# A change to a kernel

A Trainium2 kernel in Tile for eight cores. Each change is traced through the code before it is run; then its result is given, and at the end why.

## The inputs

From the reference program:

~~~python
kernel_name = 'mk_adaln_d1_jaxref_r4_916952'
~~~

The reference program's inputs, by name, type and shape, before any split over the cores:

~~~text
L0_attn_x: bfloat16 [2, 2048, 256]
L0_attn_ln1_w: bfloat16 [256]
L0_attn_ln1_b: bfloat16 [256]
L0_attn_q_w: bfloat16 [64, 256]
L0_attn_q_b: bfloat16 [64]
L0_attn_k_w: bfloat16 [64, 256]
L0_attn_k_b: bfloat16 [64]
L0_attn_v_w: bfloat16 [256, 256]
L0_attn_v_b: bfloat16 [256]
L0_attn_o_w: bfloat16 [256, 256]
L0_attn_o_b: bfloat16 [256]
L0_attn_ln2_w: bfloat16 [256]
L0_attn_ln2_b: bfloat16 [256]
L0_attn_f1_w: bfloat16 [1024, 256]
L0_attn_f1_b: bfloat16 [1024]
L0_attn_f2_w: bfloat16 [256, 1024]
L0_attn_f2_b: bfloat16 [256]
L0_ffn_gate_w: bfloat16 [8, 256]
L0_ffn_w1: bfloat16 [8, 1024, 256]
L0_ffn_b1: bfloat16 [8, 1024]
L0_ffn_w2: bfloat16 [8, 256, 1024]
L0_ffn_b2: bfloat16 [8, 256]
L0_c: bfloat16 [2, 256]
L0_wmod: bfloat16 [256, 1536]
~~~

## The kernel

This version passes the check below.

~~~python
from contextlib import ExitStack
from concourse import bass, mybir
from concourse.libnrt import PhysicalAddress, get_dma_mask_from_physical, logical_to_physical_core_id
BF = mybir.dt.bfloat16
F16 = mybir.dt.float16
F32 = mybir.dt.float32
I32 = mybir.dt.int32
U32 = mybir.dt.uint32
ALU = mybir.AluOpType
ACT = mybir.ActivationFunctionType
ENG = mybir.EngineType
ALL = ("core_a", "core_b", "hbm")
SHARE = {
    "w1n": ("raw", 4), "f1n": ("raw", 4), "ys": ("raw", 4), "f2n": ("raw", 4), "w2n": ("raw", 4),
    "cT0": ("raw", 4), "cT1": ("raw", 4),
    "ho": ("ho", 1), "pre": ("ho", 1), "h": ("xe", 2), "x": ("xe", 2), "xe": ("xe", 2), "x1": ("x1", 1), "xf": ("x1", 1),
    "fw": ("hs", 2), "hs": ("hs", 2), "w1T": ("pe", 2), "w2T": ("pe", 2), "pe": ("pe", 2),
    "wmod": ("wy", 1), "cmp0": ("wy", 1), "cmp1": ("xb", 1),
    "n0": ("n", 2), "hn": ("n", 2), "hn2": ("n", 2), "n3": ("n", 2),
    "xnT": ("xnT", 1), "x2T": ("xnT", 1), "eqk": ("eqk", 1), "posr": ("eqk", 1),
}
def input_shard_spec():
    return {
        "L0_attn_x": ("core_a", ("core_b", "hbm"), None),
        "L0_c": ("core_a", None),
        "L0_ffn_w1": (ALL, None, None),
        "L0_ffn_w2": (ALL, None, None),
    }
def kernel(tc, ins, outs):
    nc = tc.nc
    V, S, G, T = nc.vector, nc.scalar, nc.gpsimd, nc.tensor
    out = outs[0]
    def a(n):
        return ins["L0_attn_" + n]
    def f(n):
        return ins["L0_ffn_" + n]
    with tc.sbuf_pool(name="sb", bufs=1) as sb, tc.psum_pool(name="ps", bufs=1) as pp, ExitStack() as es:
        def tl(shape, dt, name, bufs=1):
            tag, bufs = SHARE.get(name, (name, bufs))
            return sb.tile(shape, dt, name=name, tag=tag, bufs=bufs)
        def pt(shape, dt, name, tag="ps", bufs=5):
            return pp.tile(shape, dt, name=name, tag=tag, bufs=bufs)
        kvall = tl([64, 8, 260], BF, "kvall")
        w1all = [tl([128, 8, 1024], BF, f"w1all{k}") for k in range(2)]
        w2all = tl([128, 8, 2048], BF, "w2all")
        oall = [tl([128, 8, 256], BF, f"oall{i}") for i in range(4)]
        cc = es.enter_context(
            tc.collective(
                replica_groups=[list(range(8))],
                shared_outs=[t[:] for t in [kvall, *w1all, w2all, *oall]],
                sems=7,
            )
        )
        es.enter_context(tc.manual_schedule(engines={ENG.PE, ENG.DVE, ENG.Activation, ENG.Pool}))
        ones = tl([128, 256], BF, "ones")
        V.memset(ones[:], 1.0)
        idb = tl([128, 128], BF, "idb")
        G.affine_select(out=idb[:], in_=ones[:, 0:128], pattern=[[-1, 128]], compare_op=ALU.is_equal, fill=0.0, base=0, channel_multiplier=1)
        eps = tl([128, 1], F32, "eps")
        V.memset(eps[:], 1e-5)
        one = tl([128, 1], F32, "one")
        V.memset(one[:], 1.0)
        warm = tl([128, 1], F32, "warm")
        S.activation(warm[:], eps[:], ACT.Tanh)
        neg1 = tl([128, 1], F32, "neg1")
        V.memset(neg1[:], -1.0)
        va6 = tl([6, 128], BF, "va6")
        qkb = tl([128, 128], BF, "qkb")
        V.memset(qkb[:], 0.0)
        V.memset(qkb[32:33, :], 1.0)
        vbo = tl([128, 256], BF, "vbo")
        V.memset(vbo[:], 0.0)
        vr = tl([128, 128], BF, "vr")
        V.memset(vr[:], 0.0)
        yls = [tl([128, 2, 1024], BF, f"yl{j}") for j in range(2)]
        V.memset(yls[0][:], 0.0)
        crow = tl([2, 128], BF, "crow")
        x = tl([128, 4, 256], BF, "x")
        xv = a("x")[0].rearrange("(i p) d -> p i d", p=128)
        wmod = tl([128, 2, 1536], BF, "wmod")
        wm = ins["L0_wmod"].rearrange("(k p) f -> p k f", p=128)
        qkn = tl([128, 256], BF, "qkn")
        wvn = tl([128, 2, 256], BF, "wvn")
        won = tl([128, 2, 256], BF, "won")
        w1n = tl([128, 8, 256], BF, "w1n")
        f1n = tl([128, 8, 256], BF, "f1n")
        f2n = tl([128, 2, 1024], BF, "f2n")
        w2n = tl([128, 2, 1024], BF, "w2n")
        ob = tl([128, 2, 256], BF, "ob")
        gwn = tl([8, 256], BF, "gwn")
        L = nc.sync.dma_start
        L(out=x[:, 0:2, :], in_=xv[:, 0:2, :])
        L(out=crow[:], in_=ins["L0_c"][:, :].rearrange("o (k p) -> (o k) p", p=128))
        L(out=x[:, 2:4, :], in_=xv[:, 2:4, :])
        L(out=wmod[:, :, 0:512], in_=wm[:, :, 0:512])
        L(out=w1n[:], in_=f("w1")[0].rearrange("(h p) d -> p h d", p=128))
        L(out=qkn[0:64, :], in_=a("q_w")[:, :])
        L(out=qkn[64:128, :], in_=a("k_w")[:, :])
        L(out=won[:], in_=a("o_w").rearrange("(k p) d -> p k d", p=128))
        L(out=wvn[:], in_=a("v_w").rearrange("(k p) d -> p k d", p=128))
        L(out=wmod[:, :, 512:1536], in_=wm[:, :, 512:1536])
        L(out=f1n[:], in_=a("f1_w").rearrange("(h p) d -> p h d", p=128))
        L(out=w2n[:], in_=f("w2")[0].rearrange("(k p) h -> p k h", p=128))
        L(out=f2n[:], in_=a("f2_w").rearrange("(k p) h -> p k h", p=128))
        def vec(dst, lo, n, src):
            G.dma_start(out=dst[lo : lo + n, :], in_=src.rearrange("(k p) -> k p", p=128))
        vec(va6, 0, 2, a("ln1_w"))
        vec(va6, 2, 2, a("ln1_b"))
        vec(va6, 4, 2, a("v_b"))
        G.dma_start(out=gwn[:], in_=f("gate_w")[:, :])
        G.dma_start(out=qkb[0:1, 0:64], in_=a("q_b").rearrange("(o p) -> o p", o=1))
        G.dma_start(out=qkb[0:1, 64:128], in_=a("k_b").rearrange("(o p) -> o p", o=1))
        G.dma_start(out=ob[:, 0, :], in_=a("o_b").rearrange("(o p) -> o p", o=1).to_broadcast([128, 256]))
        G.dma_start(out=ob[:, 1, :], in_=a("f2_b").rearrange("(o p) -> o p", o=1).to_broadcast([128, 256]))
        vec(vr, 88, 2, a("ln2_w"))
        vec(vr, 90, 2, a("ln2_b"))
        vec(vr, 92, 8, a("f1_b"))
        G.dma_start(out=vr[0:64, :], in_=f("b1").rearrange("e (h p) -> (e h) p", p=128))
        G.dma_start(out=vr[64:80, :], in_=f("b2").rearrange("e (h p) -> (e h) p", p=128))
        va = tl([128, 4, 260], BF, "va")
        G.memset(va[:, :, 256:260], 1.0)
        kv = tl([64, 260], BF, "kv")
        G.memset(kv[:, 256:260], 0.0)
        onesf = tl([128, 128], F32, "onesf")
        G.memset(onesf[:], 1.0)
        negm = tl([128, 128], F32, "negm")
        G.memset(negm[:], -1.0 / 256)
        idf = tl([128, 128], F32, "idf")
        G.affine_select(out=idf[:], in_=onesf[:], pattern=[[-1, 128]], compare_op=ALU.is_equal, fill=0.0, base=0, channel_multiplier=1)
        mask = tl([128, 3, 128], BF, "mask")
        G.memset(mask[:, 1, :], 1.0)
        for j in (0, 2):
            G.affine_select(out=mask[:, j, :], in_=ones[:, 0:128], pattern=[[1, 128]], compare_op=ALU.is_ge, fill=0.0, base=0, channel_multiplier=-1)
        pid = G.partition_id()
        wtab = tl([128, 8, 4], F32, "wtab")
        G.memset(wtab[:], 0.0)
        for p in (1, 2, 3, 5, 6, 7):
            G.memset(wtab[:, p, 0 : p % 4], 1.0)
        wsel = tl([128, 4], F32, "wsel")
        G.tensor_copy(wsel[:], wtab[:, bass.ds(pid, 1), :].rearrange("p o r -> p (o r)"))
        ust = tl([128, 128], BF, "ust")
        def stats(src, tiles, name):
            n = len(tiles)
            st = tl([128, n, 6], F32, name + "st")
            mv = tl([128, n, 2], F32, name + "mv")
            for j, i in enumerate(tiles):
                V.bn_stats(st[:, j, :], src[:, i, :])
            for j in range(n):
                V.bn_aggr(mv[:, j, :], st[:, j, :])
            return mv
        def rstd_sqrt(mv, name):
            n = mv.shape[1]
            sd = tl([128, n], F32, name + "sd")
            S.activation(sd[:], mv[:, :, 1], ACT.Sqrt, bias=eps[:])
            return recip(sd, name), sd
        def recip(sd, name):
            r = tl([128, sd.shape[1]], F32, name + "r")
            V.reciprocal(out=r[:], in_=sd[:])
            return r
        def rstd_newton(E, mv, name):
            n = mv.shape[1]
            v = tl([128, n], F32, name + "v")
            E.tensor_scalar(out=v[:], in0=mv[:, :, 1], scalar1=1e-5, scalar2=None, op0=ALU.add)
            y = tl([128, n], F32, name + "y0")
            E.tensor_scalar(out=y[:].bitcast(I32), in0=v[:].bitcast(I32), scalar1=-0.5, scalar2=float(0x5F3759DF), op0=ALU.mult, op1=ALU.add)
            for it in range(2):
                s = tl([128, n], F32, f"{name}s{it}")
                E.tensor_tensor(out=s[:], in0=y[:], in1=y[:], op=ALU.mult)
                c = tl([128, n], F32, f"{name}c{it}")
                y2 = tl([128, n], F32, f"{name}y{it + 1}")
                if E is V:
                    E.scalar_tensor_tensor(out=c[:], in0=s[:], scalar=-0.5, in1=v[:], op0=ALU.mult, op1=ALU.mult)
                    E.scalar_tensor_tensor(out=y2[:], in0=c[:], scalar=1.5, in1=y[:], op0=ALU.add, op1=ALU.mult)
                else:
                    E.tensor_tensor(out=c[:], in0=s[:], in1=v[:], op=ALU.mult)
                    E.tensor_scalar(out=c[:], in0=c[:], scalar1=-0.5, scalar2=1.5, op0=ALU.mult, op1=ALU.add)
                    E.tensor_tensor(out=y2[:], in0=c[:], in1=y[:], op=ALU.mult)
                y = y2
            return y
        def send(dst, src, s):
            cc.remote_dma_broadcast_einops(dst, src, remote_sem=cc.sems[s], repeat="R p f -> S p R f")
        def gt(shape, dt, name):
            return pt(shape, dt, name, tag="gp", bufs=3)
        def warm_pe(n, dep=None, tag="gp"):
            p = pt([128, 256], F32, "wp", tag=tag, bufs={"gp": 3, "ps": 5}[tag])
            d = ones[:, 0:128] if dep is None else dep
            for _ in range(n):
                T.matmul(p[0 : d.shape[1], :], d, ones[:], start=True, stop=True)
        def evac(E, dst, src):
            (E.copy if E is S else E.tensor_copy)(dst, src)
        def trans1q(E, src, dst, k, q):
            p = gt([128, 512], BF, "tp")
            for t in range(4):
                T.transpose(p[:, t * 128 : t * 128 + 128], src[:, q * 4 + t, k * 128 : k * 128 + 128], idb[:])
            evac(E, dst[:, q * 512 : q * 512 + 512], p[:])
        def trans2q(E, src, dst, q):
            p = gt([128, 2, 256], BF, "tp")
            for t in range(2):
                for k in range(2):
                    c = (q * 2 + t) * 128
                    T.transpose(p[:, t, k * 128 : k * 128 + 128], src[:, k, c : c + 128], idb[:])
            evac(E, dst[:, q * 512 : q * 512 + 512], p[:].rearrange("p t d -> p (t d)"))
        def norm1(E, src, dst, i, mv, j, r, nm=None):
            if E is S:
                S.activation(dst[:, i, :], src[:, i, :], ACT.Identity, bias=nm[:], scale=r[:, j : j + 1])
            else:
                V.tensor_scalar(out=dst[:, i, :], in0=src[:, i, :], scalar1=mv[:, j, 0:1], scalar2=r[:, j : j + 1], op0=ALU.subtract, op1=ALU.mult)
        def negmean(mv, j, r, name):
            nm = tl([128, 1], F32, name)
            V.scalar_tensor_tensor(out=nm[:], in0=mv[:, j, 0:1], scalar=-1.0, in1=r[:, j : j + 1], op0=ALU.mult, op1=ALU.mult)
            return nm
        def bc(t, n=2):
            return t.unsqueeze(1).to_broadcast([128, n, 256])
        A, B = (0, 1), (2, 3)
        hA, hB = slice(0, 2), slice(2, 4)
        cp = pt([128, 2], BF, "cp")
        T.transpose(cp[:], crow[:], idb[0:2, 0:2])
        kv0 = T.partition_id() // 4 * 4
        th = tl([128, 2], F32, "th")
        S.activation(th[:], cp[:], ACT.Tanh, scale=0.5)
        S.activation(warm[:], th[:, 0:1], ACT.Sqrt, scale=0.0)
        mv0A = stats(x, A, "l0A")
        ch = tl([128, 2], F32, "ch")
        V.tensor_scalar(out=ch[:], in0=cp[:], scalar1=0.5, scalar2=None, op0=ALU.mult)
        scc = tl([128, 2], BF, "scc")
        V.scalar_tensor_tensor(out=scc[:], in0=th[:], scalar=1.0, in1=ch[:], op0=ALU.add, op1=ALU.mult)
        warm_pe(3)
        mp = pt([128, 512], F32, "mp")
        for k in range(2):
            T.matmul(mp[:], scc[:, k : k + 1].to_broadcast([128, 128]), wmod[:, k, 0:512], start=(k == 0), stop=(k == 1))
        warm_pe(3)
        mv0B = stats(x, B, "l0B")
        r0A, _ = rstd_sqrt(mv0A, "l0A")
        n0 = tl([128, 4, 256], BF, "n0")
        norm1(V, x, n0, 0, mv0A, 0, r0A)
        norm1(V, x, n0, 1, mv0A, 1, r0A)
        r0B, _ = rstd_sqrt(mv0B, "l0B")
        norm1(V, x, n0, 2, mv0B, 0, r0B)
        sa = tl([128, 256], BF, "sa")
        ca1 = tl([128, 256], BF, "ca1")
        S.activation(ca1[:], mp[:, 256:512], ACT.Identity, bias=one[:])
        S.copy(sa[:], mp[:, 0:256])
        norm1(S, x, n0, 3, mv0B, 1, r0B, negmean(mv0B, 1, r0B, "l0Bnm"))
        h = tl([128, 4, 256], BF, "h")
        def modulate(R):
            V.tensor_tensor(out=n0[:, R, :], in0=n0[:, R, :], in1=bc(ca1[:]), op=ALU.mult)
            V.tensor_tensor(out=h[:, R, :], in0=n0[:, R, :], in1=bc(sa[:]), op=ALU.add)
        modulate(hA)
        mv1A = stats(h, A, "l1A")
        modulate(hB)
        vcp = pt([128, 6], BF, "vcp")
        T.transpose(vcp[:], va6[:], idb[0:6, 0:6])
        v6 = tl([128, 6], F32, "v6")
        V.tensor_copy(v6[:], vcp[:])
        vcb = tl([128, 2], BF, "vcb")
        V.tensor_copy(vcb[:], vcp[:, 4:6])
        w1T = tl([128, 2, 1024], BF, "w1T")
        for q in range(2):
            trans1q(S, w1n, w1T[:, 0, :], 0, q)
        send(w1all[0][:, :, 0:512], w1T[:, 0, 0:512], 1)
        sd1A = tl([128, 2], F32, "l1Asd")
        S.activation(sd1A[:], mv1A[:, :, 1], ACT.Sqrt, bias=eps[:])
        mv1B = stats(h, B, "l1B")
        r1A = recip(sd1A, "l1A")
        wqp = pt([128, 2, 128], BF, "wqp")
        for k in range(2):
            T.transpose(wqp[:, k, :], qkn[:, k * 128 : k * 128 + 128], idb[:])
        wqk = tl([128, 2, 128], BF, "wqk")
        S.copy(wqk[:], wqp[:])
        wop = pt([128, 2, 256], BF, "wop")
        for k in range(2):
            for o in range(2):
                T.transpose(wop[:, k, o * 128 : o * 128 + 128], won[:, o, k * 128 : k * 128 + 128], idb[:])
        woT = tl([128, 2, 256], BF, "woT")
        S.copy(woT[:], wop[:])
        warm_pe(4)
        wvp = pt([128, 2, 256], F32, "wvp")
        for k in range(2):
            for m in range(2):
                T.matmul(wvp[:, k, :], wvn[:, m, k * 128 : k * 128 + 128], woT[:, m, :], start=(m == 0), stop=(m == 1))
        vbp = pt([1, 256], F32, "vbp")
        for m in range(2):
            T.matmul(vbp[:], vcb[:, m : m + 1], woT[:, m, :], start=(m == 0), stop=(m == 1))
        warm_pe(3)
        hn = tl([128, 4, 256], BF, "hn")
        norm1(V, h, hn, 0, mv1A, 0, r1A)
        norm1(V, h, hn, 1, mv1A, 1, r1A)
        r1B, sd1B = rstd_sqrt(mv1B, "l1B")
        norm1(V, h, hn, 2, mv1B, 0, r1B)
        norm1(V, h, hn, 3, mv1B, 1, r1B)
        wov = tl([128, 2, 256], BF, "wov")
        S.copy(wov[:], wvp[:])
        def transposed(src, dst, tiles, w, b, E1):
            n = len(tiles) * 128
            c0 = tiles[0] * 128
            for k in range(2):
                p = pt([128, n], BF, "xtp")
                for j, i in enumerate(tiles):
                    T.transpose(p[:, j * 128 : j * 128 + 128], src[:, i, k * 128 : k * 128 + 128], idb[:])
                if k == 0 and E1 is S:
                    S.activation(dst[:, k, c0 : c0 + n], p[:], ACT.Identity, bias=b[:, k : k + 1], scale=w[:, k : k + 1])
                else:
                    V.tensor_scalar(out=dst[:, k, c0 : c0 + n], in0=p[:], scalar1=w[:, k : k + 1], scalar2=b[:, k : k + 1], op0=ALU.mult, op1=ALU.add)
        xnT = tl([128, 2, 512], BF, "xnT")
        transposed(hn, xnT, A, v6[:, 0:2], v6[:, 2:4], S)
        mcp = pt([128, 8], F32, "mcp")
        for j, c0 in enumerate((512, 640, 1280, 1408, 768, 896, 1024, 1152)):
            for k in range(2):
                T.matmul(mcp[:, j : j + 1], wmod[:, k, c0 : c0 + 128], scc[:, k : k + 1], start=(k == 0), stop=(k == 1))
        gtp = pt([128, 2, 8], BF, "gtp")
        for k in range(2):
            T.transpose(gtp[:, k, :], gwn[:, k * 128 : k * 128 + 128], idb[0:8, 0:8])
        mcs = tl([128, 8], F32, "mcs")
        S.copy(mcs[:], mcp[:])
        gT = tl([128, 2, 8], F32, "gT")
        S.copy(gT[:], gtp[:])
        S.activation(warm[:], mcs[:, 0:1], ACT.Exp, scale=0.0)
        kp = gt([128, 4, 64], F32, "kp")
        T.matmul(kp[:], ones[:, 0:128], qkb[:, 64:128].unsqueeze(1).to_broadcast([128, 4, 64]), start=True, stop=False, skip_group_check=True)
        vps = [gt([128, 2, 256], F32, "vp") for _ in range(2)]
        def vbias(vp):
            T.matmul(vp[:], ones[:, 0:128], vbo[:].unsqueeze(1).to_broadcast([128, 2, 256]), start=False, stop=True, skip_group_check=True)
        def kmm(i):
            for k in range(2):
                T.matmul(kp[:, i, :], xnT[:, k, i * 128 : i * 128 + 128], wqk[:, k, 64:128], start=False, stop=(k == 1), skip_group_check=True)
        def vmm(i):
            for k in range(2):
                T.matmul(vps[i // 2][:, i % 2, :], xnT[:, k, i * 128 : i * 128 + 128], wov[:, k, :], start=(k == 0 and i % 2 == 0), stop=False, skip_group_check=True)
        transposed(hn, xnT, B, v6[:, 0:2], v6[:, 2:4], V)
        V.tensor_copy(vbo[0:1, :], vbp[:])
        for i in (0, 1):
            kmm(i)
        for i in (0, 1):
            vmm(i)
        for i in (2, 3):
            kmm(i)
        vbias(vps[0])
        for i in (2, 3):
            vmm(i)
        vbias(vps[1])
        mc = tl([128, 8], F32, "mc")
        lo = tl([128, 4], F32, "lo")
        hi = tl([128, 4], F32, "hi")
        sg = tl([128, 4], F32, "sg")
        G.tensor_scalar(out=lo[:], in0=mcs[:, 0:4], scalar1=-0.25, scalar2=None, op0=ALU.min)
        G.tensor_scalar(out=hi[:], in0=mcs[:, 0:4], scalar1=0.25, scalar2=None, op0=ALU.max)
        G.tensor_scalar(out=sg[:], in0=mcs[:, 0:4], scalar1=0.0, scalar2=None, op0=ALU.is_ge)
        G.tensor_tensor(out=hi[:], in0=hi[:], in1=lo[:], op=ALU.subtract)
        G.tensor_tensor(out=hi[:], in0=hi[:], in1=sg[:], op=ALU.mult)
        G.tensor_tensor(out=mc[:, 0:4], in0=hi[:], in1=lo[:], op=ALU.add)
        G.tensor_copy(mc[:, 4:6], mcs[:, 4:6])
        G.tensor_scalar(out=mc[:, 6:8], in0=mcs[:, 6:8], scalar1=1.0, scalar2=None, op0=ALU.add)
        ga, gb, sb_, cb1 = mc[:, 0:2], mc[:, 2:4], mc[:, 4:6], mc[:, 6:8]
        gS = tl([128, 2, 8], F32, "gS")
        for k in range(2):
            G.tensor_scalar(out=gS[:, k, :], in0=gT[:, k, :], scalar1=cb1[:, k : k + 1], scalar2=None, op0=ALU.mult)
        ho = tl([128, 4, 256], F32, "ho")
        for i in range(4):
            G.tensor_tensor(out=ho[:, i, :], in0=h[:, i, :], in1=ob[:, 0, :], op=ALU.add)
        id2 = tl([64, 2, 64], BF, "id2")
        for j in range(2):
            G.tensor_copy(id2[:, j, :], idb[0:64, 0:64])
        wid = tl([64, 3, 128], BF, "wid")
        for r in range(3):
            G.tensor_scalar(out=wid[:, r, :], in0=id2[:].rearrange("p a b -> p (a b)"), scalar1=wsel[0:64, r : r + 1], scalar2=None, op0=ALU.mult)
        ek = tl([128, 4, 64], F32, "ek")
        k2 = tl([128, 4, 2, 64], BF, "k2")
        S.activation(ek[:], kp[:], ACT.Exp, bias=neg1[:])
        V.tensor_copy(va[:, 1, 0:256], vps[0][:, 1, :])
        V.scalar_tensor_tensor(out=k2[:, :, 0, :], in0=ek[:], scalar=1.0, in1=kp[:], op0=ALU.min, op1=ALU.max)
        S.copy(va[:, 0, 0:256], vps[0][:, 0, :])
        S.copy(va[:, 2, 0:256], vps[1][:, 0, :])
        V.tensor_copy(va[:, 3, 0:256], vps[1][:, 1, :])
        S.copy(k2[:, :, 1, :], k2[:, :, 0, :])
        qp = pt([128, 256], F32, "qp")
        def qmm(hf):
            R = slice(hf * 64, hf * 64 + 64)
            T.matmul(qp[R, :], qkb[:, 0:64], ones[:], start=True, stop=False)
            for k in range(2):
                T.matmul(qp[R, :], wqk[:, k, 0:64], xnT[:, k, hf * 256 : hf * 256 + 256], start=False, stop=(k == 1))
        qmm(0)
        kvp = pt([64, 257], F32, "kvp")
        for i in range(4):
            T.matmul(kvp[:], k2[:, i, 0, :], va[:, i, 0:257], start=(i == 0), stop=(i == 3))
        V.tensor_copy(kv[:, 0:257], kvp[:])
        send(kvall[:], kv[:], 0)
        send(w1all[0][:, :, 512:1024], w1T[:, 0, 512:1024], 1)
        qmm(1)
        kTp = pt([128, 4, 128], BF, "kTp")
        for i in range(4):
            T.transpose(kTp[:, i, :], k2[:, i, :, :].rearrange("p a b -> p (a b)"), idb[:])
        h0p = pt([128, 257], F32, "h0p")
        for i in range(2):
            T.matmul(h0p[:], k2[:, i, :, :].rearrange("p a b -> p (a b)"), va[:, i, 0:257], start=(i == 0), stop=(i == 1))
        eq = tl([128, 256], F32, "eqk")
        S.activation(eq[:], qp[:], ACT.Exp, bias=neg1[:])
        kT = tl([128, 256], BF, "kT")
        for hf in range(2):
            R = slice(hf * 64, hf * 64 + 64)
            V.tensor_copy(kT[R, :].rearrange("p (j t) -> p j t", j=2), kTp[R, hf * 2 : hf * 2 + 2, :])
        qT = tl([128, 256], BF, "qT")
        V.scalar_tensor_tensor(out=qT[:], in0=eq[:], scalar=1.0, in1=qp[:], op0=ALU.min, op1=ALU.max)
        h0 = tl([128, 257], BF, "h0")
        S.copy(h0[:], h0p[:])
        S.activation(warm[:], eq[:, 0:1], ACT.Sqrt, scale=0.0)
        sT = []
        for hf in range(2):
            R = slice(hf * 64, hf * 64 + 64)
            sp = gt([128, 384], F32, "sp")
            T.matmul(sp[:, 0:256], kT[R, 0:128], qT[R, 0:256], start=True, stop=True)
            T.matmul(sp[:, 256:384], kT[R, 128:256], qT[R, 128:256], start=True, stop=True)
            s_ = tl([128, 384], BF, f"sT{hf}")
            V.tensor_tensor(out=s_[:], in0=sp[:], in1=mask[:].rearrange("p a b -> p (a b)"), op=ALU.mult)
            sT.append(s_)
        gap = gt([128, 256], F32, "gap")
        for k in range(2):
            T.matmul(gap[:, k * 128 : k * 128 + 128], mc[:, k : k + 1].to_broadcast([128, 128]), idf[:], start=True, stop=True)
        gar = tl([128, 256], F32, "gar")
        S.copy(gar[:], gap[:])
        gad = tl([128, 2, 128], BF, "gad")
        for k in range(2):
            S.activation(gad[:, k, :], idb[:], ACT.Identity, scale=mc[:, k : k + 1])
        xb = tl([128, 4, 256], F32, "xb")
        xbr = tl([128, 256], F32, "xbr")
        G.tensor_tensor(out=xbr[:], in0=gar[:], in1=ob[:, 1, :], op=ALU.mult)
        for i in range(4):
            G.tensor_tensor(out=xb[:, i, :], in0=x[:, i, :], in1=xbr[:], op=ALU.add)
        fw = tl([128, 4160], BF, "fw")
        f1T = fw[:, 0:2048].rearrange("p (k h) -> p k h", k=2)
        f2T = fw[:, 2048:4160].rearrange("p (t d) -> p t d", t=8)
        def gate2(E, q):
            p = gt([128, 2, 256], F32, "tp")
            for t in range(2):
                for k in range(2):
                    c = (q * 2 + t) * 128
                    T.matmul(p[:, t, k * 128 : k * 128 + 128], f2n[:, k, c : c + 128], gad[:, k, :], start=True, stop=True)
            evac(E, f2T[:, q * 2 : q * 2 + 2, 0:256], p[:])
        nps = []
        def local(i):
            hf, j = i // 2, i % 2
            R = slice(hf * 64, hf * 64 + 64)
            np_ = pt([128, 257], F32, "nump")
            T.matmul(np_[:], sT[hf][:, j * 128 : j * 128 + 128], va[:, hf * 2, 0:257], start=True, stop=False)
            if j:
                T.matmul(np_[:], sT[hf][:, 256:384], va[:, i, 0:257], start=False, stop=False)
            if hf:
                T.matmul(np_[:], qT[R, j * 128 : j * 128 + 128], h0[R, :], start=False, stop=False)
            nps.append(np_)
        trans1q(V, f1n, f1T[:, 0, :], 0, 0)
        trans1q(S, w1n, w1T[:, 1, :], 1, 0)
        local(0), local(1), local(2), local(3)
        trans1q(V, f1n, f1T[:, 1, :], 1, 0)
        w2T = tl([128, 2048], BF, "w2T")
        cc.wait_inc(cc.sems[0], 16, acquire=[kvall[:]])
        pfp = pt([128, 257], F32, "pfp")
        for r in range(3):
            T.matmul(pfp[:], wid[:, r, :], kvall[:, bass.ds(kv0 + r, 1), 0:257].rearrange("p o f -> p (o f)"), start=(r == 0), stop=(r == 2))
        pf = tl([128, 257], BF, "pf")
        V.tensor_copy(pf[:], pfp[:])
        trans1q(S, w1n, w1T[:, 1, :], 1, 1)
        send(w1all[1][:], w1T[:, 1, :], 1)
        cc.wait_inc(cc.sems[1], 48, acquire=[w1all[0][:], w1all[1][:]])
        for i in range(4):
            hf, j = i // 2, i % 2
            R = slice(hf * 64, hf * 64 + 64)
            T.matmul(nps[i][:], qT[R, j * 128 : j * 128 + 128], pf[R, :], start=False, stop=True)
        x1 = tl([128, 4, 256], F32, "x1")
        den = tl([128, 4], F32, "den")
        def den1(i):
            V.tensor_scalar(out=den[:, i : i + 1], in0=nps[i][:, 256:257], scalar1=1e-6, scalar2=None, op0=ALU.add)
        def rec1(i):
            V.reciprocal(out=den[:, i : i + 1], in_=den[:, i : i + 1])
        def x11(i):
            V.scalar_tensor_tensor(out=x1[:, i, :], in0=nps[i][:, 0:256], scalar=den[:, i : i + 1], in1=ho[:, i, :], op0=ALU.mult, op1=ALU.add)
        hn2 = tl([128, 4, 256], BF, "hn2")
        x2T = tl([128, 2, 512], BF, "x2T")
        den1(0), den1(1), rec1(0), rec1(1), x11(0), x11(1)
        gsp = gt([128, 2, 8], F32, "gsp")
        for k in range(2):
            T.matmul(gsp[:, 0, :], negm[:], gS[:, k, :], start=(k == 0), stop=(k == 1))
        for k in range(2):
            T.matmul(gsp[:, 1, :], sb_[:, k : k + 1].to_broadcast([128, 128]), gT[:, k, :], start=(k == 0), stop=(k == 1))
        gsc = tl([128, 2, 8], F32, "gsc")
        V.tensor_copy(gsc[:], gsp[:])
        gC = tl([128, 2, 8], F32, "gC")
        gaC = tl([128, 2, 8], BF, "gaC")
        for k in range(2):
            G.tensor_tensor(out=gC[:, k, :], in0=gsc[:, 0, :], in1=gS[:, k, :], op=ALU.add)
        for k in range(2):
            G.tensor_scalar(out=gaC[:, k, :], in0=gC[:, k, :], scalar1=mc[:, k : k + 1], scalar2=None, op0=ALU.mult)
        trans1q(S, f1n, f1T[:, 0, :], 0, 1)
        trans1q(S, f1n, f1T[:, 1, :], 1, 1)
        vrp = gt([128, 128], BF, "vrp")
        T.transpose(vrp[:], vr[:], idb[:])
        vc = tl([128, 128], F32, "vc")
        S.copy(vc[:], vrp[:])
        gate2(S, 0)
        warm_pe(4, tag="ps")
        fgp = gt([128, 8, 8], F32, "fgp")
        for t in range(8):
            for k in range(2):
                T.matmul(fgp[:, t, :], f2n[:, k, t * 128 : t * 128 + 128], gaC[:, k, :], start=(k == 0), stop=(k == 1))
        mv2A = stats(x1, A, "l2A")
        den1(2), den1(3), rec1(2), rec1(3)
        sd2A = tl([128, 2], F32, "l2Asd")
        S.activation(sd2A[:], mv2A[:, :, 1], ACT.Sqrt, bias=eps[:])
        S.activation(warm[:], sd2A[:, 0:1], ACT.Gelu, scale=0.0)
        x11(2)
        r2A = recip(sd2A, "l2A")
        norm1(V, x1, hn2, 0, mv2A, 0, r2A)
        norm1(V, x1, hn2, 1, mv2A, 1, r2A)
        S.copy(f2T[:, :, 256:264], fgp[:])
        warm_pe(4, tag="ps")
        transposed(hn2, x2T, A, vc[:, 88:90], vc[:, 90:92], S)
        x11(3)
        mv2B = stats(x1, B, "l2B")
        r2B = rstd_newton(V, mv2B, "l2B")
        norm1(V, x1, hn2, 2, mv2B, 0, r2B)
        norm1(V, x1, hn2, 3, mv2B, 1, r2B)
        pre = tl([128, 4, 256], F32, "pre")
        for i in range(4):
            G.tensor_tensor(out=pre[:, i, :], in0=x1[:, i, :], in1=gar[:], op=ALU.mult)
            G.tensor_tensor(out=pre[:, i, :], in0=pre[:, i, :], in1=xb[:, i, :], op=ALU.add)
        G.affine_select(out=ust[:], in_=ones[:, 0:128], pattern=[[1, 128]], compare_op=ALU.is_gt, fill=0.0, base=0, channel_multiplier=-1)
        iota8 = tl([128, 8], F32, "iota8")
        G.iota(iota8[:], pattern=[[1, 8]], base=0, channel_multiplier=0, allow_small_or_imprecise_dtypes=True)
        slotid = tl([128, 4], F32, "slotid")
        G.iota(slotid[:], pattern=[[128, 4]], base=0, channel_multiplier=1, allow_small_or_imprecise_dtypes=True)
        iota1 = tl([128, 512], F16, "iota1")
        G.iota(iota1[:], pattern=[[1, 512]], base=1, channel_multiplier=0, allow_small_or_imprecise_dtypes=True)
        x2 = tl([128, 4, 256], F32, "x2")
        n3 = tl([128, 4, 256], BF, "n3")
        xf = tl([128, 2, 2, 2, 128], F32, "xf")
        lg = tl([128, 4, 8], F32, "lg")
        mx = tl([128, 4, 8], F32, "mx")
        mi = tl([128, 4, 8], U32, "mi")
        mif = tl([128, 4, 2], F32, "mif")
        m12 = tl([128, 4, 2, 8], BF, "m12")
        yp, gls = {}, {}
        def f1mm(hf, t):
            gp = gt([128, 256], F32, "gp")
            for k in range(2):
                T.matmul(gp[:], f1T[:, k, t * 128 : t * 128 + 128], x2T[:, k, hf * 256 : hf * 256 + 256], start=(k == 0), stop=(k == 1))
            gls[t] = gl = tl([128, 256], BF, "gl", bufs=4)
            S.activation(gl[:], gp[:], ACT.Gelu, bias=vc[:, 92 + t : 93 + t])
        def f2mm(hf, t):
            for j in range(2):
                if t == 0:
                    yp[hf, j] = pt([128, 264], F32, "yp")
                T.matmul(yp[hf, j][:], gls[t][:, j * 128 : j * 128 + 128], f2T[:, t, :], start=(t == 0), stop=(t == 7), skip_group_check=True)
        def addx2(hf):
            for j in range(2):
                V.tensor_tensor(out=x2[:, hf * 2 + j, :], in0=yp[hf, j][:, 0:256], in1=pre[:, hf * 2 + j, :], op=ALU.add)
        def xftrans(hf, E):
            p = pt([128, 2, 2, 128], F32, "xfp")
            for j in range(2):
                for k in range(2):
                    T.transpose(p[:, j, k, :], pre[:, hf * 2 + j, k * 128 : k * 128 + 128], idf[:])
            for j in range(2):
                evac(E, xf[:, hf, j, :, :], p[:, j, :, :])
        def logits(hf):
            for j in range(2):
                for k in range(2):
                    T.matmul(yp[hf, j][:, 256:264], xf[:, hf, j, k, :], gC[:, k, :], start=False, stop=False, skip_group_check=True)
        def top2(hf, r3):
            tiles = (A, B)[hf]
            for j, i in enumerate(tiles):
                V.scalar_tensor_tensor(out=lg[:, i, :], in0=yp[hf, j][:, 256:264], scalar=r3[:, j : j + 1], in1=gsc[:, 1, :], op0=ALU.mult, op1=ALU.add)
            for i in tiles:
                V.max(mx[:, i, :], lg[:, i, :])
            for i in tiles:
                V.max_index(mi[:, i, :], mx[:, i, :], lg[:, i, :])
            R = (hA, hB)[hf]
            V.tensor_copy(mif[:, R, :], mi[:, R, 0:2])
            V.tensor_tensor(
                out=m12[:, R, :, :],
                in0=iota8[:].unsqueeze(1).unsqueeze(1).to_broadcast([128, 2, 2, 8]),
                in1=mif[:, R, :].unsqueeze(3).to_broadcast([128, 2, 2, 8]),
                op=ALU.is_equal,
            )
        f1mm(0, 0)
        f1mm(0, 1)
        V.memset(yls[1][:], 0.0)
        gb2 = tl([128, 8, 2], F32, "gb2")
        G.tensor_tensor(out=gb2[:], in0=vc[:, 64:80].rearrange("p (e k) -> p e k", k=2), in1=gb.unsqueeze(1).to_broadcast([128, 8, 2]), op=ALU.mult)
        for t in range(2, 10):
            if t < 8:
                f1mm(0, t)
            if t in (2, 3, 5):
                gate2(S, {2: 1, 3: 2, 5: 3}[t])
            if t in (4, 6, 7, 8):
                trans2q(V, w2n, w2T, {4: 0, 6: 1, 7: 2, 8: 3}[t])
            f2mm(0, t - 2)
            if t == 8:
                xftrans(0, V)
        send(w2all[:], w2T[:], 2)
        cc.wait_inc(cc.sems[2], 16, acquire=[w2all[:]])
        transposed(hn2, x2T, B, vc[:, 88:90], vc[:, 90:92], V)
        logits(0)
        addx2(0)
        mv3A = stats(x2, A, "l3A")
        r3A = rstd_newton(V, mv3A, "l3A")
        for t in range(10):
            if t < 8:
                f1mm(1, t)
            if t >= 2:
                f2mm(1, t - 2)
            if t == 3:
                xftrans(1, V)
            if t == 6:
                logits(1)
        top2(0, r3A)
        norm1(V, x2, n3, 0, mv3A, 0, r3A)
        norm1(V, x2, n3, 1, mv3A, 1, r3A)
        S.activation(warm[:], gls[7][:, 0:1], ACT.Sqrt, scale=0.0)
        warm_pe(8)
        addx2(1)
        mv3B = stats(x2, B, "l3B")
        r3B, _ = rstd_sqrt(mv3B, "l3B")
        warm_pe(8, n3[:, 0, 0:128])
        top2(1, r3B)
        for j in range(2):
            norm1(S, x2, n3, 2 + j, mv3B, j, r3B, negmean(mv3B, j, r3B, f"l3Bnm{j}"))
        dl = tl([128, 4], F32, "dl")
        g12 = tl([128, 2, 4], F32, "g12")
        warm_pe(8)
        zero8 = tl([128, 8], F32, "zero8")
        V.memset(zero8[:], 0.0)
        bs = tl([128, 2, 9], F32, "bs")
        V.memset(bs[:], 0.0)
        rkp = pt([128, 5, 2, 8], F32, "rkp")
        mflat = m12[:].rearrange("p i c e -> p i (c e)")
        rflat = rkp[:].rearrange("p i c e -> p i (c e)")
        T.matmul(rflat[:, 0:4, :], ust[:], mflat, start=True, stop=False, skip_group_check=True)
        for i in range(4):
            T.matmul(rflat[:, i + 1 : 5, :], ones[:, 0:128], mflat[:, i : i + 1, :].to_broadcast([128, 4 - i, 16]), start=False, stop=False, skip_group_check=True)
            T.matmul(rkp[:, :, 1, :], ones[:, 0:128], m12[:, i, 0:1, :].to_broadcast([128, 5, 8]), start=False, stop=(i == 3), skip_group_check=True)
        slots = tl([128, 8], I32, "slots")
        V.tensor_scalar(out=slots[:], in0=rkp[:, 4, 1, :], scalar1=1.0, scalar2=None, op0=ALU.max)
        rk2 = tl([128, 4, 2, 8], F32, "rk2")
        V.scalar_tensor_tensor(out=rk2[:], in0=rkp[:, 0:4, :, :], scalar=1.0, in1=m12[:], op0=ALU.add, op1=ALU.mult)
        G.tensor_tensor(out=dl[:], in0=mx[:, :, 1], in1=mx[:, :, 0], op=ALU.subtract)
        S.activation(dl[:], dl[:], ACT.Tanh, scale=0.5)
        G.tensor_scalar(out=g12[:, 0, :], in0=dl[:], scalar1=-0.5, scalar2=0.5, op0=ALU.mult, op1=ALU.add)
        G.tensor_scalar(out=g12[:, 1, :], in0=dl[:], scalar1=0.5, scalar2=0.5, op0=ALU.mult, op1=ALU.add)
        rk = tl([128, 4, 8], F32, "rk")
        V.tensor_tensor(out=rk[:], in0=rk2[:, :, 0, :], in1=rk2[:, :, 1, :], op=ALU.add)
        warm_pe(12)
        WHY = "sums of 0/1 masks over this core's 512 tokens, each token choosing two different experts"
        shp = {}
        regv = {}
        for eng, nm, et in ((T, "t", ENG.PE), (V, "v", ENG.DVE), (S, "s", ENG.Activation)):
            _, cv = nc.values_load_multi_w_load_instructions(slots[0:1, :], engines=[et], min_val=1, max_val=512, skip_runtime_bounds_check_because=WHY)
            regs = [eng.shape_register(e) for e in range(8)]
            for q in range(2):
                eng.move_shape(regs[q * 4 : q * 4 + 4], [[(1, cv[q * 4 + j])] for j in range(4)])
            shp[nm] = regs
        cmp_ = [tl([128, 2, 1024], BF, f"cmp{c}") for c in range(2)]
        cT = [tl([128, 4, 512], BF, f"cT{c}") for c in range(2)]
        posr = tl([128, 2, 512], F16, "posr")
        pos = tl([128, 4, 2], F16, "pos")
        pes, xes, hss, pys = {}, {}, {}, {}
        def sr(ap, nm, e):
            return ap.shape_from_register(shp[nm][e])
        def onehot(e):
            pes[e] = pe = tl([128, 4, 512], BF, "pe")
            for i in range(4):
                V.tensor_scalar(out=sr(pe[:, i, :], "v", e), in0=sr(iota1[:], "v", e), scalar1=rk[:, i, e : e + 1], scalar2=None, op0=ALU.is_equal)
        def gather(e):
            xes[e] = xe = tl([128, 2, 512], BF, "xe", bufs=2)
            for d in range(2):
                px = pt([128, 512], F32, "px")
                for i in range(4):
                    T.matmul(sr(px[:], "t", e), n3[:, i, d * 128 : d * 128 + 128], sr(pes[e][:, i, :], "t", e), start=(i == 0), stop=(i == 3))
                if d == 0:
                    V.tensor_scalar(out=sr(xe[:, d, :], "v", e), in0=sr(px[:], "v", e), scalar1=cb1[:, d : d + 1], scalar2=sb_[:, d : d + 1], op0=ALU.mult, op1=ALU.add)
                else:
                    S.activation(sr(xe[:, d, :], "s", e), sr(px[:], "s", e), ACT.Identity, bias=sb_[:, d : d + 1], scale=cb1[:, d : d + 1])
        def hidden(e, t):
            if t == 0:
                hss[e] = tl([128, 8, 512], BF, "hs")
            hs = hss[e]
            ph = pt([128, 512], F32, "ph")
            for k in range(2):
                T.matmul(sr(ph[:], "t", e), w1all[k][:, e, t * 128 : t * 128 + 128], sr(xes[e][:, k, :], "t", e), start=(k == 0), stop=(k == 1))
            b = vc[:, e * 8 + t : e * 8 + t + 1]
            if t % 2 == 0:
                V.tensor_scalar(out=sr(hs[:, t, :], "v", e), in0=sr(ph[:], "v", e), scalar1=b, scalar2=0.0, op0=ALU.add, op1=ALU.max)
            else:
                S.activation(sr(hs[:, t, :], "s", e), sr(ph[:], "s", e), ACT.Relu, bias=b)
        def output(e, j):
            d = j // 4
            if j % 4 == 0:
                pys[e, d] = pt([128, 512], F32, "py", tag="gp", bufs=3)
            py = pys[e, d]
            for t in (j % 4 * 2, j % 4 * 2 + 1):
                T.matmul(sr(py[:], "t", e), w2all[:, e, t * 256 + d * 128 : t * 256 + d * 128 + 128], sr(hss[e][:, t, :], "t", e), start=(t == 0), stop=(t == 7))
            if j % 4 == 3:
                S.activation(sr(yls[e % 2][:, d, 0:512], "s", e), sr(py[:], "s", e), ACT.Identity, bias=gb2[:, e, d : d + 1], scale=gb[:, d : d + 1])
        def compact(e, E1):
            yl = yls[e % 2]
            V.tensor_copy(cmp_[0][:, :, bass.ds(base[V][8 + e], 512)], yl[:, :, 0:512])
            E1.tensor_copy(cmp_[1][:, :, bass.ds(base[E1][16 + e], 512)], yl[:, :, bass.ds(base[E1][e], 512)])
        def combiner(j):
            G.tensor_scalar(out=cT[j % 2][:, j // 2, :], in0=posr[:, j % 2, :], scalar1=slotid[:, j // 2 : j // 2 + 1], scalar2=None, op0=ALU.is_equal)
        onehot(0)
        onehot(1)
        gather(0)
        rks = tl([128, 5, 2, 8], F32, "rks")
        V.tensor_copy(rks[:], rkp[:])
        for c in range(2):
            V.tensor_tensor_scan(out=bs[:, c, 1:9], data0=rks[:, 4, c, :], data1=zero8[:], initial=0.0, op0=ALU.add, op1=ALU.add)
        vals = tl([128, 3, 8], I32, "vals")
        off = tl([128, 2, 8], F32, "off")
        pm = tl([128, 4, 2, 8], F32, "pm")
        vf = tl([128, 3, 8], F32, "vf")
        G.tensor_copy(vf[:, 0, :], rks[:, 4, 0, :])
        G.tensor_copy(vf[:, 1, :], bs[:, 0, 0:8])
        G.tensor_tensor(out=vf[:, 2, :], in0=bs[:, 1, 0:8], in1=bs[:, 0, 0:8], op=ALU.subtract)
        G.tensor_copy(vals[:], vf[:])
        G.tensor_copy(off[:, 0, :], bs[:, 0, 0:8])
        G.tensor_tensor(out=off[:, 1, :], in0=bs[:, 1, 0:8], in1=bs[:, 0, 1:9], op=ALU.subtract)
        G.tensor_tensor(out=pm[:], in0=rks[:, 0:4, :, :], in1=off[:].unsqueeze(1).to_broadcast([128, 4, 2, 8]), op=ALU.add)
        G.tensor_tensor(out=pm[:], in0=pm[:], in1=m12[:], op=ALU.mult)
        base = {}
        def bases(E, eng):
            _, base[E] = nc.values_load_multi_w_load_instructions(vals[0:1, :, :].rearrange("p a e -> p (a e)"), engines=[eng], min_val=0, max_val=512, skip_runtime_bounds_check_because=WHY)
        bases(G, ENG.Pool)
        for e in range(-1, 8):
            for t in range(8):
                if e + 1 < 8:
                    hidden(e + 1, t)
                if e >= 0:
                    output(e, t)
                if t == 3:
                    if e + 2 < 8:
                        gather(e + 2)
                    if e >= 1:
                        compact(e - 1, G if e < 7 else V)
            if e + 3 < 8:
                onehot(e + 3)
            if e == -1:
                pos32 = tl([128, 4, 2], F32, "pos32")
                V.tensor_reduce(out=pos32[:], in_=pm[:], axis=mybir.AxisListType.X, op=ALU.add)
                V.tensor_copy(pos[:], pos32[:])
                bases(V, ENG.DVE)
                for c in range(2):
                    pp_ = pt([128, 512], F32, "posp")
                    for i in range(4):
                        T.matmul(pp_[:, i * 128 : i * 128 + 128], pos[:, i, c : c + 1].to_broadcast([128, 128]), idb[:], start=True, stop=True)
                    S.copy(posr[:, c, :], pp_[:])
            if e < 7:
                combiner(e + 1)
        warm_pe(8, tag="ps")
        compact(7, V)
        ys = tl([128, 2, 4, 256], BF, "ys")
        for c in range(2):
            for s in range(4):
                tp = pt([128, 256], BF, "tp")
                for d in range(2):
                    T.transpose(tp[:, d * 128 : d * 128 + 128], cmp_[c][:, d, s * 128 : s * 128 + 128], idb[:])
                (S.copy if s % 2 else V.tensor_copy)(ys[:, c, s, :], tp[:])
        o2s = {}
        for i in range(4):
            ab = [pt([128, 256], F32, "ab") for c in range(2)]
            for c in range(2):
                for s in range(4):
                    T.matmul(ab[c][:], cT[c][:, s, i * 128 : i * 128 + 128], ys[:, c, s, :], start=(s == 0), stop=(s == 3))
            o1 = tl([128, 256], F32, "o1", bufs=2)
            V.scalar_tensor_tensor(out=o1[:], in0=ab[0][:], scalar=g12[:, 0, i : i + 1], in1=x2[:, i, :], op0=ALU.mult, op1=ALU.add)
            o2s[i] = o2 = tl([128, 256], BF, f"o2{i}")
            V.scalar_tensor_tensor(out=o2[:], in0=ab[1][:], scalar=g12[:, 1, i : i + 1], in1=o1[:], op0=ALU.mult, op1=ALU.add)
        ov = out.rearrange("b n d -> (b n) d").rearrange("(r i p) d -> p i r d", r=8, p=128)
        for arm in tc.SwitchCoreId([ENG.Pool, ENG.SP, ENG.Activation]):
            rank = arm.logical % 8
            phys = logical_to_physical_core_id(arm.logical - rank, arm.node_id_4, trn_type="TRN2")
            pa = PhysicalAddress.from_phys(phys)
            for i in range(4):
                cc.remote_dma(
                    oall[i][:, rank, :],
                    o2s[i][:],
                    remote_sem=cc.sems[3 + i],
                    pid=pa.pnc,
                    routing_id=pa.rid,
                    dma_engine_mask=get_dma_mask_from_physical(arm.pa.phys, phys),
                )
            if rank == 0:
                for i in range(4):
                    cc.wait_inc(cc.sems[3 + i], 96, acquire=[oall[i][:]])
                    (nc.sync if i % 2 == 0 else nc.scalar).dma_start(out=ov[:, i, :, :], in_=oall[i][:])
~~~

## The check

Each version is built for the chip and then run in the instruction-level simulator with its race detector on. The run must end, and the outputs must be finite and agree with the reference within bounds. A version can fail by a data race, a semaphore race, a deadlock, NaN or inf, wrong values, a read of memory that it has not written, or a refusal by the build. The simulator fills memory that was never written with NaN and refuses most reads of bytes that still belong to an earlier tile. Tile gives a tile its slot at its first write; tiles of one tag take their slots in the order in which the code first writes them, while other ready work may be reordered; a deadlock over slots is found when the kernel is built.

## Change 1, to the kernel above

~~~diff
--- before.py
+++ after.py
@@ -13,7 +13,7 @@
 SHARE = {
     "w1n": ("raw", 4), "f1n": ("raw", 4), "ys": ("raw", 4), "f2n": ("raw", 4), "w2n": ("raw", 4),
     "cT0": ("raw", 4), "cT1": ("raw", 4),
-    "ho": ("ho", 1), "pre": ("ho", 1), "h": ("xe", 2), "x": ("xe", 2), "xe": ("xe", 2), "x1": ("x1", 1), "xf": ("x1", 1),
+    "ho": ("ho", 1), "pre": ("raw", 4), "h": ("xe", 2), "x": ("xe", 2), "xe": ("xe", 2), "x1": ("x1", 1), "xf": ("x1", 1),
     "fw": ("hs", 2), "hs": ("hs", 2), "w1T": ("pe", 2), "w2T": ("pe", 2), "pe": ("pe", 2),
     "wmod": ("wy", 1), "cmp0": ("wy", 1), "cmp1": ("xb", 1),
     "n0": ("n", 2), "hn": ("n", 2), "hn2": ("n", 2), "n3": ("n", 2),
@@ -338,6 +338,7 @@
         for i in (2, 3):
             vmm(i)
         vbias(vps[1])
+        warm_pe(1, tag="ps")
         mc = tl([128, 8], F32, "mc")
         lo = tl([128, 4], F32, "lo")
         hi = tl([128, 4], F32, "hi")
@@ -389,6 +390,7 @@
         kTp = pt([128, 4, 128], BF, "kTp")
         for i in range(4):
             T.transpose(kTp[:, i, :], k2[:, i, :, :].rearrange("p a b -> p (a b)"), idb[:])
+        warm_pe(2, tag="ps")
         h0p = pt([128, 257], F32, "h0p")
         for i in range(2):
             T.matmul(h0p[:], k2[:, i, :, :].rearrange("p a b -> p (a b)"), va[:, i, 0:257], start=(i == 0), stop=(i == 1))
@@ -500,6 +502,11 @@
         for t in range(8):
             for k in range(2):
                 T.matmul(fgp[:, t, :], f2n[:, k, t * 128 : t * 128 + 128], gaC[:, k, :], start=(k == 0), stop=(k == 1))
+        pre = tl([128, 4, 256], F32, "pre")
+        def prefix(i):
+            G.tensor_tensor(out=pre[:, i, :], in0=x1[:, i, :], in1=gar[:], op=ALU.mult)
+            G.tensor_tensor(out=pre[:, i, :], in0=pre[:, i, :], in1=xb[:, i, :], op=ALU.add)
+        prefix(0), prefix(1)
         mv2A = stats(x1, A, "l2A")
         den1(2), den1(3), rec1(2), rec1(3)
         sd2A = tl([128, 2], F32, "l2Asd")
@@ -517,10 +524,7 @@
         r2B = rstd_newton(V, mv2B, "l2B")
         norm1(V, x1, hn2, 2, mv2B, 0, r2B)
         norm1(V, x1, hn2, 3, mv2B, 1, r2B)
-        pre = tl([128, 4, 256], F32, "pre")
-        for i in range(4):
-            G.tensor_tensor(out=pre[:, i, :], in0=x1[:, i, :], in1=gar[:], op=ALU.mult)
-            G.tensor_tensor(out=pre[:, i, :], in0=pre[:, i, :], in1=xb[:, i, :], op=ALU.add)
+        prefix(2), prefix(3)
         G.affine_select(out=ust[:], in_=ones[:, 0:128], pattern=[[1, 128]], compare_op=ALU.is_gt, fill=0.0, base=0, channel_multiplier=-1)
         iota8 = tl([128, 8], F32, "iota8")
         G.iota(iota8[:], pattern=[[1, 8]], base=0, channel_multiplier=0, allow_small_or_imprecise_dtypes=True)
@@ -578,36 +582,32 @@
                 in1=mif[:, R, :].unsqueeze(3).to_broadcast([128, 2, 2, 8]),
                 op=ALU.is_equal,
             )
-        f1mm(0, 0)
-        f1mm(0, 1)
-        V.memset(yls[1][:], 0.0)
+        G.memset(yls[1][:], 0.0)
         gb2 = tl([128, 8, 2], F32, "gb2")
         G.tensor_tensor(out=gb2[:], in0=vc[:, 64:80].rearrange("p (e k) -> p e k", k=2), in1=gb.unsqueeze(1).to_broadcast([128, 8, 2]), op=ALU.mult)
-        for t in range(2, 10):
-            if t < 8:
-                f1mm(0, t)
-            if t in (2, 3, 5):
-                gate2(S, {2: 1, 3: 2, 5: 3}[t])
-            if t in (4, 6, 7, 8):
-                trans2q(V, w2n, w2T, {4: 0, 6: 1, 7: 2, 8: 3}[t])
-            f2mm(0, t - 2)
-            if t == 8:
+        for s in range(18):
+            if s < 16:
+                f1mm(s // 8, s % 8)
+            if s in (2, 3, 5):
+                gate2(S, {2: 1, 3: 2, 5: 3}[s])
+            if s >= 2:
+                f2mm((s - 2) // 8, (s - 2) % 8)
+            if s == 6:
+                transposed(hn2, x2T, B, vc[:, 88:90], vc[:, 90:92], V)
+            if 7 <= s <= 10:
+                trans2q(V, w2n, w2T, s - 7)
+            if s == 10:
+                send(w2all[:], w2T[:], 2)
+                cc.wait_inc(cc.sems[2], 16, acquire=[w2all[:]])
+                addx2(0)
                 xftrans(0, V)
-        send(w2all[:], w2T[:], 2)
-        cc.wait_inc(cc.sems[2], 16, acquire=[w2all[:]])
-        transposed(hn2, x2T, B, vc[:, 88:90], vc[:, 90:92], V)
-        logits(0)
-        addx2(0)
-        mv3A = stats(x2, A, "l3A")
-        r3A = rstd_newton(V, mv3A, "l3A")
-        for t in range(10):
-            if t < 8:
-                f1mm(1, t)
-            if t >= 2:
-                f2mm(1, t - 2)
-            if t == 3:
+                mv3A = stats(x2, A, "l3A")
+                r3A = rstd_newton(V, mv3A, "l3A")
+            if s == 12:
+                logits(0)
+            if s == 13:
                 xftrans(1, V)
-            if t == 6:
+            if s == 15:
                 logits(1)
         top2(0, r3A)
         norm1(V, x2, n3, 0, mv3A, 0, r3A)
~~~

### Trace

1. Hunks in order.
   - SHARE: `pre` leaves tag `ho` (1 slot) for tag `raw` (4 slots).
   - `warm_pe(1, tag="ps")` follows `vbias(vps[1])`: one extra PSUM tile of tag `ps` (5 slots).
   - `warm_pe(2, tag="ps")` sits between `kTp` and `h0p`: another `ps` tile.
   - `pre` and `prefix(i)` are defined after the `fgp` matmuls; `prefix(0), prefix(1)` go there on Pool.
   - `prefix(2), prefix(3)` stand at the old site.
   - `V.memset(yls[1][:], 0.0)` becomes `G.memset`; the two expert-free loops merge into `for s in range(18)`, moving `transposed(B)`, `trans2q`, the `w2T` send, `addx2(0)`, `xftrans` and `logits`.

2. `raw` slot sizes. `w1n`, `f1n` are 8·256·2 = 4096 B per partition; `f2n`, `w2n` are 2·1024·2 = 4096 B; `pre` is 4·256·4 = 4096 B; `ys` and both `cT` are 4096 B. The slot size does not grow, and `ho` alone keeps its 4096 B slot. SBUF total is unchanged.

3. Does `pre` find a `raw` slot? First-write order is `w1n`, `f1n`, `w2n`, `f2n` (loads), then `pre`, `cT0`, `cT1`, `ys`. The fifth write needs one earlier tile finished. The last reader of `w1n` is `trans1q(S, w1n, w1T[:, 1, :], 1, 1)`, printed before the prefix-state matmuls into `nps`. `prefix(0)` already needs `x1[0]`, which needs those matmuls. So PE is past `w1n` without anything that Pool issues from `prefix(0)` on.

4. Do the three later `raw` tiles find slots? `f1n` ends at `trans1q(S, f1n, f1T[:, 1, :], 1, 1)`, `f2n` at `gate2(S, 3)` in trip 5, `w2n` at trip 10. All precede `combiner(0)`. Four tiles retire for four successors, even with `pre` still held. No wait circle over this tag.

5. New Pool order: `gC`, `gaC`, `prefix(0)`, `prefix(1)`, `prefix(2)`, `prefix(3)`, the selects and iotas, `memset`, `gb2`. Operands of `prefix(0)`: `x1` from `x11(0)` on Vector, `gar` from `S.copy(gar[:], gap[:])`, `xb` from earlier Pool work. All are SBUF fp32, so the rule in the Trainium skill's PSUM page that GpSimd cannot touch PSUM is kept. `prefix(2)` and `prefix(3)` need `x11(2)` and `x11(3)`, both printed before on Vector. Nothing between on Vector waits for a Pool product that follows: `fgp` needs `gaC`, which precedes the prefixes.

6. First added warm tile. `warm_pe` picks `bufs={"gp": 3, "ps": 5}[tag]`, matching the tag. It writes `p[0:128, :]` of a 1024 B fp32 tile, one bank, start and stop set, never read, as the existing calls do. Can it starve? Earlier `ps` occupants are `vbp` (read by `V.tensor_copy(vbo...)`, before `vbias`), the `xtp` pair, `mcp`, `gtp`, `wvp`; their readers are all issued earlier and none waits on this warm matmul. PE gets a slot.

7. Second added warm tile. `ps` tiles then: `qp`, `kvp`, `kTp`, the warm tile, `h0p`: five at most, exactly 5 slots even if none of the others is evacuated. `nump` tiles follow; `qp` frees at `qT`, `kTp` at `kT`, `kvp` at `kv`, `h0p` at `S.copy(h0...)`, the warm tile when its matmuls end. `local(i)` needs `sT`, which already needs `qT`. No circle. Peak PSUM stays 5 + 3 = 8 banks.

8. Merged loop, early trips. s=0,1: only `f1mm(0,0)`, `f1mm(0,1)`. s=2: `f1mm(0,2)`, `gate2(S,1)`, `f2mm(0,0)`. `f2mm(0,2)` at s=4 needs q=1 (s=2); `f2mm(0,4)` at s=6 needs q=2 (s=3); `f2mm(0,6)` at s=8 needs q=3 (s=5). Quarter 0 and columns 256:264 come from before the loop. Every `f2T` block is written first.

9. The seam. s=6 transposes `hn2` B into `x2T[:, :, 256:512]`; s=8 is `f1mm(1,0)`, its first reader. `hn2` B was written by the two `norm1` calls before. Would `gls[t]`, keyed only by t, be overwritten too soon? At s=8 `gls[0]` is replaced while `f2mm(0,6)` reads `gls[6]`; s=9 replaces `gls[1]` and reads `gls[7]`; s=10 replaces `gls[2]` and `f2mm(1,0)` reads the new `gls[0]`. The lag of two holds, and `bufs=4` covers three live tiles.

10. s=10: `f2mm(1,0)` opens `yp[1,0]`, `yp[1,1]`. With `yp[0,*]` kept until `top2(0)`, that is four `ps` slots; `xfp` is the fifth, the `xtp` pair of s=6 having been evacuated by Vector. Would a strict rotation of slots deadlock here? The passing order `yp, yp, xfp, xtp, xtp, yp` would put the sixth on live `yp[0,0]` under rotation, so a free slot is what is taken. At s=13 `xfp` again uses the fifth.

11. `addx2(0)` at s=10 comes after `f2mm(0,7)` at s=9, so columns 0:256 are complete. `logits(0)` at s=12 adds to columns 256:264 of the same bank with `start=False`; bits there were set by the 264-wide `f2mm`, and starts in `yp[1,*]` hit other banks, so per the skill's PSUM page these sums are not cleared. PE write and Vector read of one tile are ordered by dependence. `logits(1)` at s=15 lies between `f2mm(1,4)` and `f2mm(1,7)`, after the start at s=10 and after `xftrans(1)` at s=13.

12. `xf` shares one slot with `x1`. Its first write on Vector (s=10) waits for `prefix(3)` on Pool, which needs `x11(3)`, earlier on Vector. `pre` rows 0,1 are ready for `xftrans(0)`. Closed without a loop.

13. `trans2q` runs at s=7..10 with q=0..3, so all 2048 columns of `w2T` exist before `send(w2all[:], w2T[:], 2)`. The wait stays 16 on semaphore 2, one send per core, after the send; no core's send depends on its own wait. `gp` tiles at those trips are `gp` and `tp`, each evacuated by ScalarE or Vector work whose inputs precede. The later `pe` tiles reuse `w1T` and `w2T` slots after their sends.

14. Remaining: the `G.memset` of `yls[1]` precedes every ScalarE write of it in `output(1, ·)`; it is an SBUF bf16 target. `top2(0)` follows both `logits(0)` and `r3A`. `gls[7]` for the Sqrt warm-up is from s=15. Names `gar`, `xb`, `x1` exist when `prefix` runs. The engine that carries `cc.wait_inc` is not printed; no printed dependence makes any placement circular.

15. Weighing: nothing found certain or possible. The riskiest new access is `pre` in the `w1n` slot, closed by the last `w1n` transpose preceding the `nps` matmuls that `x1` needs; next is the fifth `ps` slot at s=10, closed by the evacuated `xtp` pair. The arithmetic is unchanged, so the forecast is a pass.

Verdict before the run: it passes the check (chance of passing: 88 in 100).

### Result

The version passed the check.

## Why change 1 passed

A near version read memory that it had not written, or went out of bounds:

~~~text
concourse.bass_interp.WorkerFailure: Worker process crashed during simulation: 1 (exit code 1), 2 (exit code 1), 3 (exit code 1), 4 (exit code 1), 5 (exit code 1), 6 (exit code 1), 7 (exit code 1), 8 (exit code 1)
Worker 1 raised RuntimeError: Attempt to read data for sbuf tensor pre_617 (id: 112) accessed memory that's potentially conflicting with
- ho_417 (line 40, id: 86)
(The other workers' errors are in this exception's `raised`, and on stderr.)
~~~

From that version to this one:

~~~diff
--- before.py
+++ after.py
@@ -14,5 +14,5 @@
     "w1n": ("raw", 4), "f1n": ("raw", 4), "ys": ("raw", 4), "f2n": ("raw", 4), "w2n": ("raw", 4),
     "cT0": ("raw", 4), "cT1": ("raw", 4),
-    "ho": ("ho", 1), "pre": ("ho", 1), "h": ("xe", 2), "x": ("xe", 2), "xe": ("xe", 2), "x1": ("x1", 1), "xf": ("x1", 1),
+    "ho": ("ho", 1), "pre": ("raw", 4), "h": ("xe", 2), "x": ("xe", 2), "xe": ("xe", 2), "x1": ("x1", 1), "xf": ("x1", 1),
     "fw": ("hs", 2), "hs": ("hs", 2), "w1T": ("pe", 2), "w2T": ("pe", 2), "pe": ("pe", 2),
     "wmod": ("wy", 1), "cmp0": ("wy", 1), "cmp1": ("xb", 1),
@@ -507,4 +507,5 @@
             G.tensor_tensor(out=pre[:, i, :], in0=x1[:, i, :], in1=gar[:], op=ALU.mult)
             G.tensor_tensor(out=pre[:, i, :], in0=pre[:, i, :], in1=xb[:, i, :], op=ALU.add)
+        prefix(0), prefix(1)
         mv2A = stats(x1, A, "l2A")
         den1(2), den1(3), rec1(2), rec1(3)
~~~

The change could most easily have broken at the rows of `pre`. `addx2(0)` and `xftrans(0, V)` at s=10 read `pre[:, 0, :]` and `pre[:, 1, :]`, and the only writers of those rows are the calls `prefix(0), prefix(1)`. Rows 2 and 3 come from `prefix(2), prefix(3)`.

The near version lacks `prefix(0), prefix(1)` and keeps `"pre": ("ho", 1)`. Its later calls give `pre` the slot but fill only rows 2 and 3; rows 0 and 1 still belong to `ho`. The message says so: a read of `pre_617` meets `ho_417`. It does not name the reading instruction, which is likely one of the two reads at s=10. The rule is that most reads of bytes that still belong to an earlier tile are refused; the message and the check's statement give it.

The added call supplies the writes. The tag edit explains only why `ho` is named. The missing call with tag `raw`, and the added call with tag `ho`, are not run. In the kernel before the change, `for i in range(4)` wrote all four rows.

The new slot also holds: `raw` tiles are 4096 bytes per partition each, and `w1n` has its last read on PE before the `nps` matmuls that `x1` needs.

On a chip. No chip run of this version is shown, and a pass in the simulator leaves that open.

The trace in hindsight. The forecast was right. One premise of step 14 proves false. Step 5 decides it by listing all four `prefix` calls ahead of the reads, with step 12 taking rows 0 and 1 as ready. No step asks outright whether each row of `pre` has a writer, which is where the near version failed; step 15 ranks the slot of `pre` as the riskiest access instead. Recounted: 4096 bytes per partition for each `raw` tile, five `ps` tiles in step 7, `gls[7]` written at s=15. Step 10 infers from the passing order that a free slot is taken. Step 14 assumes that some engine carries `cc.wait_inc`; by default it executes nothing and holds no engine, and this core's later accesses to the acquired buffers wait. The pass settles the slot doubts of steps 3, 4 and 10 for the build and simulator.

To carry over. When a loop that fills a tile is split into separate calls at several places, count the calls against every row that later code reads; the tile's first write claims the slot but leaves unwritten rows belonging to the earlier tile.
